# A change to a kernel

A Trainium2 kernel in raw Bass. Each change is traced through the code before it is run; then its result is given, and at the end why.

## The inputs

From the reference program:

~~~python
kernel_name = 'mk_gnn_resnorm_d4_gnn_r64_0cca1a'
~~~

The reference program's inputs, by name, type and shape:

~~~text
x: float32 [50000, 128]
src: int32 [25000]
dst: int32 [25000]
edge_type_9: int32 [25000]
edge_weight: float32 [25000]
L0_gnn_Wq: float32 [128, 128]
L0_gnn_bq: float32 [128]
L0_gnn_Wk: float32 [128, 128]
L0_gnn_bk: float32 [128]
L0_gnn_Wv: float32 [128, 128]
L0_gnn_bv: float32 [128]
L0_gnn_Ws: float32 [128, 128]
L0_gnn_bs: float32 [128]
L0_gnn_Wg: float32 [384, 1]
L0_gnn_bg: float32 [1]
L0_gnn_gamma: float32 [128]
L0_gnn_beta: float32 [128]
L0_gnn_alpha: float32 []
L1_gnn_pool_w: float32 [128, 128]
L1_gnn_pool_b: float32 [128]
L1_gnn_final_w: float32 [128, 256]
L1_gnn_final_b: float32 [128]
L2_gnn_W_msg: float32 [128, 128]
L2_gnn_b_msg: float32 [128]
L2_gnn_edge_embed: float32 [9, 128]
L2_gnn_W_ih: float32 [384, 128]
L2_gnn_W_hh: float32 [384, 128]
L2_gnn_b_ih: float32 [384]
L2_gnn_b_hh: float32 [384]
L3_gnn_W: float32 [2, 128, 128]
L3_gnn_att_src: float32 [2, 128]
L3_gnn_att_dst: float32 [2, 128]
L3_gnn_bias: float32 [2, 128]
L3_gnn_gamma: float32 [2, 128]
L3_gnn_beta: float32 [2, 128]
~~~

## The kernel

This version passes the check below. Parts that the changes do not touch are left out, as marked.

~~~python
from contextlib import ExitStack
import concourse.bass as bass
from concourse import mybir
F32 = mybir.dt.float32
BF16 = mybir.dt.bfloat16
I32 = mybir.dt.int32
ALU = mybir.AluOpType
ACT = mybir.ActivationFunctionType
P = 128
N_PASSES = 99
U = 8
BIG = 1e30
NO_ROW = 65536
PAD_DST = 60000
EPS = 1e-5
SLOPE = 0.2
class Step:
    def __init__(self, h, u):
        self.h, self.u = h, u
    def back(self, k):
        t = self.u - k
        return Step(self.h + t // U if t < 0 else self.h, t % U)
    @property
    def index(self):
        return self.h * U + self.u
    def exists(self, n):
        return not isinstance(self.h, int) or 0 <= self.index < n
class Signal:
    def __init__(self, sem, steps, before):
        self.sem, self.steps, self.before = sem, steps, before
    def at(self, step):
        return self.sem, step.h * U + (step.u + 1 + self.before)
    def end(self):
        return self.sem, self.before + self.steps
class DmaSignals:
    def __init__(self, sems, steps, dmas, before):
        self.sems, self.steps, self.unit, self.before = sems, steps, 16 * dmas, before
    def sem(self, step):
        return self.sems[step.u]
    def at(self, step):
        return self.sems[step.u], step.h * self.unit + (self.unit + self.before[step.u])
    def end(self):
        return [(s, self.before[u] + self.unit * ((self.steps - u + U - 1) // U)) for u, s in enumerate(self.sems)]
class Ring(list):
    def __getitem__(self, u):
        return list.__getitem__(self, u % len(self))
def run_steps(eng, n, lag, body, first=2):
    last = (n - 1) // U
    for j in range(first * U):
        body(Step(j // U, j % U))
    with eng.Fori(first, last) as h:
        for u in range(U):
            body(Step(h, u))
    for j in range(last * U, n + lag):
        body(Step(j // U, j % U))
def gnn_kernel(nc, x, src, dst, edge_type, edge_weight,
# ... lines 57 to 60 left out
    N, H = x.shape
    E = src.shape[0]
    HEADS = 4
    HEAD = H // HEADS
    TYPES = edge_embed.shape[0]
    L3 = W3.shape[0]
    EB = 512
    ET = EB // P
    EG = -(-E // EB)
    EPAD = EG * EB
    TILES = EPAD // P
    W0 = H + 2
    G = 4
    NB = -(-N // (G * P))
# ... lines 75 to 78 left out
    with ctx:
        def sb(name, shape, dt=F32):
            return ctx.enter_context(nc.sbuf_tensor(name, shape, dt))
        def ring(name, shape, depth, dt=F32):
            whole = sb(name, [shape[0], depth, *shape[1:]], dt)
            return Ring(whole[:, i] for i in range(depth))
        def sem(name):
            return ctx.enter_context(nc.semaphore(name))
        def dram(name, shape, dt=F32):
            return nc.dram_tensor(name, shape, dt, kind="Internal").ap()
# ... lines 89 to 97 left out
        psum = ctx.enter_context(nc.psum_tensor("psum", [P, 8, 512], F32))
# ... lines 99 to 105 left out
        one = sb("one", [P, P])
# ... lines 107 to 114 left out
        BQ, BK, BV, BS, BPOOL, WG, ASRC, ADST = 0, 1, 2, 3, 4, 5, 8, 10
# ... lines 116 to 155 left out
        def x_ring(kind):
            return x_in if kind == "n3" else x_deep
        n1 = ring("n1", [P, G, P], 4)
        n2 = ring("n2", [P, G, P], 4)
        n3 = ring("n3", [P, G, P], 2)
# ... lines 161 to 164 left out
        small = ring("small", [P, 16, G], 4)
        stats = ring("stats", [P, 2, G, 6], 2)
        mv = ring("mv", [P, 2, G, 2], 4)
        neg_mean = ring("neg_mean", [P, 2, G], 4)
        var_eps = ring("var_eps", [P, 2, G], 4)
# ... lines 170 to 189 left out
        NAMES = {
# ... lines 191 to 193 left out
            "e3": softmax_edges + "sloped h_projected",
            "n0": "turned copied product z gate gated mix stats mv scaled shifted act residual sum stats2 mv2 "
                  "moments rstd shift norm out",
            "n1": "turned copied product sum stats mv moments rstd shift out",
            "n2": "turned copied product gates rn npre n diff zd hn sum stats mv moments rstd shift out",
            "n3": "turned copied product sloped z top pair exp s0 s1 inv coef own xb y1 y2 stats mv moments rstd "
                  "shift norm scaled out",
        }
        DMAS = {
# ... lines 203 to 205 left out
            "e3": {"table": 2, "src": ET, "dst": ET, "scattered": ET},
            "n0": {"loaded": 2, "stored": 1}, "n1": {"loaded": 2, "stored": 1}, "n2": {"loaded": 2, "stored": 1},
            "n3": {"loaded": 2, "stored": 1},
        }
        passes = [("e0", 0), ("n0", 0), ("e1", 0), ("n1", 0), ("e2", 0), ("n2", 0)]
        for l in range(L3):
            passes += [("e3", l), ("n3", l)]
        sems, value = {}, {}
        def pass_signals(kind, turn):
            steps = EG if kind[0] == "e" else NB2 if kind == "n2" else NB
            names, dmas = NAMES[kind], dict(DMAS[kind])
            if kind == "n3" and turn == L3 - 1:
                names += " sum stats2 mv2 out2"
                dmas["res"] = 1
            powers = steps + {"n0": 5, "n1": 0, "n2": 1, "n3": 4}.get(kind, 0)
            found = {}
            for name in names.split():
                key = ("edge_" if kind[0] == "e" else "node_") + name
                if key not in sems:
                    sems[key], value[key] = sem(key), 0
                found[name] = Signal(sems[key], powers if name in ("moments", "rstd", "shift") else steps, value[key])
                value[key] += found[name].steps
            for name, n in dmas.items():
                key = ("edge_" if kind[0] == "e" else "node_") + name
                if key not in sems:
                    sems[key], value[key] = [sem(f"{key}{u}") for u in range(U)], [0] * U
                found[name] = DmaSignals(sems[key], steps, n, value[key])
                value[key] = [v for _, v in found[name].end()]
            return found
        LAG = {"n0": 6, "n1": 2, "n2": 3, "n3": 5}
        STORE = {"n0": 8, "n1": 5, "n2": 6, "n3": 8}
        S = {p: pass_signals(*p) for p in passes}
        PREP_LISTS, PREP_TABLE, PREP_TURNED, PREP_ALL = 1, 2, 3, 13
        N_WEIGHTS = 48
        x_of = {("e0", 0): x, ("n0", 0): (x, xa), ("e1", 0): xa, ("n1", 0): (xa, xb),
                ("e2", 0): xb, ("n2", 0): (xb, xa), ("e3", 0): xa, ("n3", 0): (xa, xb),
                ("e3", 1): xb, ("n3", 1): (xb, out)}
        def node_rows(a, step, g, nb, width):
            if isinstance(step.h, int):
                base = min(step.index * g * P, N - g * P)
            else:
                base = step.index * (g * P)
            flat = a.rearrange("n f -> (n f)")
            return flat[bass.ds(base * width, g * P * width)].rearrange("(p k) -> p k", p=P)
        def settled(eng):
            eng.sem_inc(s_settled, 1)
        block = ctx.enter_context(nc.Block())
        @block.sync
        def _(sp):
            n_w = [0]
            def load(to, frm):
                sp.dma_start(to, frm).then_inc(s_weights, 16)
                n_w[0] += 1
# ... lines 259 to 286 left out
            load(w_nat[:, HH:HH + 3, :], W_hh.rearrange("(c o) i -> o c i", c=3))
            load(w_nat[:, W3_T:W3_T + L3, :], W3.rearrange("l i o -> i l o"))
            for c, v in ((BQ, bq), (BK, bk), (BV, bv), (BS, bs), (BPOOL, pool_b)):
                load(cols[:, c:c + 1], v.unsqueeze(1))
            for c in range(3):
                load(cols[:, WG + c:WG + c + 1], Wg[c * P:(c + 1) * P, :])
            for l in range(L3):
                load(cols[:, ASRC + l:ASRC + l + 1], att_src[l].unsqueeze(1))
                load(cols[:, ADST + l:ADST + l + 1], att_dst[l].unsqueeze(1))
# ... lines 296 to 300 left out
            load(wide[:, BET0, :], beta0.partition_broadcast(P))
            for l in range(L3):
                load(wide[:, BIAS3 + l, :], bias3[l].partition_broadcast(P))
                load(wide[:, GAM3 + l, :], gamma3[l].partition_broadcast(P))
# ... lines 305 to 318 left out
                def body(step):
                    u = step.u
                    if step.back(4).exists(EG):
                        sp.wait_ge(*s["scattered"].at(step.back(4)))
                    settled(sp)
                    sp.dma_start(etab[u][:, :], edge_table[:, bass.ds(step.index * (4 * ET), 4 * ET)]
                                 ).then_inc(s["table"].sem(step), 16)
                    sp.dma_start(dstb[u][:, :], dst_pad[bass.ds(step.index * EB, EB + 1)].partition_broadcast(P)
                                 ).then_inc(s["table"].sem(step), 16)
                    if kind == "e2":
                        sp.dma_start(typeb[u][0:TYPES, :],
                                     type_pad[bass.ds(step.index * EB, EB)].partition_broadcast(TYPES)
                                     ).then_inc(s["table"].sem(step), 16)
                run_steps(sp, EG, 0, body)
            def node_moves(kind, turn):
# ... lines 334 to 342 left out
                def body(step):
                    if step.exists(nb):
                        u = step.u
                        if step.back(x_depth).exists(nb):
                            sp.wait_ge(*s[x_last].at(step.back(x_depth)))
                            settled(sp)
                        sp.dma_start(x_ring(kind)[u][:, 0:g, :].rearrange("p g f -> p (g f)"), node_rows(x_now, step, g, nb, H)
                                     ).then_inc(s["loaded"].sem(step), 16)
                        if step.back(4).exists(nb):
                            sp.wait_ge(*s[msg_last].at(step.back(4)))
                            settled(sp)
                        to = msg_in[u][:, 0:g, :] if w == W0 else msg_in[u][:, :, :].rearrange(
                            "p g f -> p (g f)")[:, 0:g * H]
                        if w == W0:
                            to = to.rearrange("p g f -> p (g f)")
                        sp.dma_start(to, node_rows(msgs, step, g, nb, w)).then_inc(s["loaded"].sem(step), 16)
                    late = step.back(3)
                    if out_sig == "out2" and late.exists(nb):
                        if late.back(4).exists(nb):
                            sp.wait_ge(*s["sum"].at(late.back(4)))
                            settled(sp)
                        sp.dma_start(x_res[late.u][:, :, :].rearrange("p g f -> p (g f)"),
                                     node_rows(xa, late, g, nb, H)).then_inc(s["res"].sem(late), 16)
                    done = step.back(STORE[kind])
                    if done.exists(nb):
                        sp.wait_ge(*s[out_sig].at(done))
                        if isinstance(done.h, int) and done.index == nb - 1:
                            sp.wait_ge(*s["stored"].at(done.back(1)))
                        settled(sp)
                        sp.dma_start(node_rows(x_new, done, g, nb, H),
                                     y_out[done.u][:, 0:g, :].rearrange("p g f -> p (g f)")
                                     ).then_inc(s["stored"].sem(done), 16)
# ... lines 375 to 380 left out
        def _(pool):
# ... lines 382 to 396 left out
            def edge_moves(kind, turn):
# ... lines 398 to 403 left out
                if kind != "e0":
                    before = passes[passes.index((kind, turn)) - 1]
                    for s_, v_ in S[before]["stored"].end():
                        pool.wait_ge(s_, v_)
                def body(step):
                    u = step.u
                    if step.exists(EG):
                        pool.wait_ge(*s["table"].at(step))
                        if step.back(4).exists(EG):
                            pool.wait_ge(*s["turned_src"].at(step.back(4)))
                        settled(pool)
                        for k in range(ET):
                            gp.indirect_dma_start(
                                out=x_src[u][:, k, :], out_offset=None, in_=x_now,
                                in_offset=bass.IndirectOffsetOnAxis(ap=etab[u][:, k:k + 1], axis=0),
                            ).then_inc(s["src"].sem(step), 16)
                        if kind in ("e0", "e3"):
                            if step.back(4).exists(EG):
                                pool.wait_ge(*s["turned_dst"].at(step.back(4)))
                            settled(pool)
                            for k in range(ET):
                                gp.indirect_dma_start(
                                    out=x_dst[u][:, k, :], out_offset=None, in_=x_now,
                                    in_offset=bass.IndirectOffsetOnAxis(ap=etab[u][:, ET + k:ET + k + 1], axis=0),
                                ).then_inc(s["dst"].sem(step), 16)
                    done = step.back(2)
                    if done.exists(EG):
                        pool.wait_ge(*s["copied"].at(done))
                        if kind == "e0" and isinstance(done.h, int) and done.index == 0:
                            pool.wait_ge(s_fill_att, 16 * 25)
                        settled(pool)
                        for k in range(ET):
                            rows_k = (row_out[done.u][:, k, :] if w == W0 else
                                      row_out[done.u][:, :, :].rearrange("p t f -> p (t f)")[:, k * H:(k + 1) * H])
                            gp.indirect_dma_start(
                                out=target,
                                out_offset=bass.IndirectOffsetOnAxis(ap=etab[done.u][:, 2 * ET + k:2 * ET + k + 1], axis=0),
                                in_=rows_k, in_offset=None, bounds_check=N - 1, oob_is_err=False,
                            ).then_inc(s["scattered"].sem(done), 16)
                run_steps(pool, EG, 2, body)
            def powers(s, step, first, second, nb, g):
                u = step.u
                one = step.back(first).exists(nb)
                two = second is not None and step.back(second).exists(nb)
                k = 1 if second is None else 2
                if one:
                    pool.wait_ge(*s["mv"].at(step.back(first)))
                if two:
                    pool.wait_ge(*s["mv2"].at(step.back(second)))
                settled(pool)
                gp.tensor_scalar(neg_mean[u][:, 0:k, 0:g], mv[u][:, 0:k, 0:g, 0], -1.0, None, ALU.mult)
                gp.tensor_scalar(var_eps[u][:, 0:k, 0:g], mv[u][:, 0:k, 0:g, 1], EPS, None, ALU.add
                                 ).then_inc(s["moments"].sem, 1)
                pool.wait_ge(*s["moments"].at(step))
                gp.tensor_tensor(rstd[u][:, 0:k, 0:g], var_eps[u][:, 0:k, 0:g], neg_half[:, 0:k, 0:g], ALU.pow
                                 ).then_inc(s["rstd"].sem, 1)
                pool.wait_ge(*s["rstd"].at(step))
                gp.tensor_tensor(shift[u][:, 0:k, 0:g], neg_mean[u][:, 0:k, 0:g], rstd[u][:, 0:k, 0:g], ALU.mult
                                 ).then_inc(s["shift"].sem, 1)
            def along(i):
                return wide[:, i, :].unsqueeze(1).broadcast_to([P, G, P])
            def node_0(turn):
                s = S["n0", 0]
                def body(step):
                    four, five = step.back(4), step.back(5)
                    if four.exists(NB):
                        pool.wait_ge(*s["norm"].at(four))
                        gp.tensor_tensor(n2[four.u], n2[four.u], along(GAM0), ALU.mult).then_inc(s["scaled"].sem, 1)
                    if five.exists(NB):
                        pool.wait_ge(*s["act"].at(five))
                        gp.tensor_tensor(n3[five.u % 2], n3[five.u % 2], x_deep[five.u], ALU.add
                                         ).then_inc(s["residual"].sem, 1)
                    powers(s, step, 2, 5, NB, G)
                pool.wait_ge(s_prep, PREP_ALL)
                run_steps(pool, NB, 5, body)
            def node_1(turn):
                s = S["n1", 0]
                run_steps(pool, NB, 0, lambda step: powers(s, step, 0, None, NB, G))
            def node_2(turn):
                s = S["n2", 0]
                def body(step):
                    one = step.back(1)
                    if one.exists(NB2):
                        pool.wait_ge(*s["n"].at(one))
                        pool.wait_ge(*s["diff"].at(one))
                        gp.tensor_tensor(n2[one.u][:, 0:G2, :], n2[one.u][:, 0:G2, :], x_deep[one.u][:, 0:G2, :], ALU.add
                                         ).then_inc(s["hn"].sem, 1)
                    powers(s, step, 1, None, NB2, G2)
                run_steps(pool, NB2, 1, body)
            def node_3(turn):
                s = S["n3", turn]
                final = turn == L3 - 1
                def body(step):
                    u = step.u
                    four = step.back(4)
                    if four.exists(NB):
                        pool.wait_ge(*s["norm"].at(four))
                        gp.tensor_tensor(n2[four.u], n2[four.u], along(GAM3 + turn), ALU.mult
                                         ).then_inc(s["scaled"].sem, 1)
                    if step.exists(NB):
                        pool.wait_ge(*s["loaded"].at(step))
                        gp.tensor_tensor(n1[u], x_in[u], along(BIAS3 + turn), ALU.add).then_inc(s["xb"].sem, 1)
                    powers(s, step, 2, 4 if final else None, NB, G)
                run_steps(pool, NB, 4, body)
            nodes = {"n0": node_0, "n1": node_1, "n2": node_2, "n3": node_3}
            for kind, turn in passes[:N_PASSES]:
                if kind[0] == "e":
                    edge_moves(kind, turn)
                else:
                    nodes[kind](turn)
        @block.tensor
        def _(pe):
            te = nc.tensor
# ... lines 517 to 528 left out
            te.matmul(banks[0][:, 0:1], wT[:, WS_T, :], gate_w[:, 0:1], start=True, stop=True)
            for l in range(L3):
                te.matmul(banks[0][:, 1 + l:2 + l], wT[:, W3_T + l, :], cols[:, ASRC + l:ASRC + l + 1],
                          start=True, stop=True)
                te.matmul(banks[0][:, 1 + L3 + l:2 + L3 + l], wT[:, W3_T + l, :], cols[:, ADST + l:ADST + l + 1],
                          start=True, stop=True)
            te.matmul(banks[0][:, 5:6], bs_wide[:, :], gate_w[:, 0:1], start=True, stop=True).then_inc(s_turned, 1)
            pe.wait_ge(s_prep, PREP_ALL)
            def turn_edges(s, step, turn, which, bank, rows_in, ready, s_ready):
                pe.wait_ge(*ready)
                if step.back(1).exists(EG):
                    pe.wait_ge(*s["copied_" + which].at(step.back(1)))
                for k in range(ET):
                    last = te.transpose(banks[bank][:, k * P:(k + 1) * P], rows_in[:, k, :], ident[:, :])
                last.then_inc(s_ready.sem, 1)
# ... lines 544 to 629 left out
            def node(kind, turn):
# ... lines 631 to 649 left out
                def products_of(now):
# ... lines 651 to 653 left out
                    if two.exists(nb):
                        pe.wait_ge(*s[{"n0": "gated", "n1": "sum", "n2": "npre", "n3": "own"}[kind]].at(two))
                    if kind == "n0":
                        te.matmul(banks[2 + d][:, :], ones_bf[:, :], split[:, 0, :], start=True, stop=True)
# ... lines 658 to 689 left out
                def body(step):
                    turn_rows(step)
                    if step.back(1).exists(nb):
                        products_of(step.back(1))
# ... lines 694 to 697 left out
        def _(act):
            sc = nc.scalar
            def fill(a, w, tile_, signal, j):
                v = a.rearrange("(p q) w -> p (q w)", p=80)
                act.dma_start(v[:, bass.ds(j * (25 * w), 25 * w)], tile_).then_inc(signal, 16)
# ... lines 703 to 707 left out
            def edge(kind, turn):
                s = S[kind, turn]
                def body(step):
                    d = step.u % 2
                    two, before = step.back(2), step.back(1)
                    last_step = isinstance(step.h, int) and step.index == EG - 1
                    if kind == "e0" and step.exists(EG) and (step.u % 2 == 1 or last_step):
                        fill(msg_rows, H, zeros_msg[:, :], s_fill_msg, step.h * (U // 2) + step.u // 2)
                    if step.exists(EG):
                        act.wait_ge(*s["turned_src"].at(step))
                        if two.exists(EG):
                            act.wait_ge(*s["h_projected" if kind == "e3" else "projected"].at(two))
                        sc.copy(srcT[d][:, :], banks[0][:, :]).then_inc(s["copied_src"].sem, 1)
                        if kind in ("e0", "e3"):
                            act.wait_ge(*s["turned_dst"].at(step))
                            sc.copy(dstT[d][:, :], banks[1][:, :]).then_inc(s["copied_dst"].sem, 1)
                        act.wait_ge(*s["projected"].at(step))
                        if kind == "e0":
                            if two.exists(EG):
                                act.wait_ge(*s["prod"].at(two))
                            sc.activation(e2[d][:, :], banks[2][:, :], ACT.Identity, bias=cols[:, BQ:BQ + 1]
                                          ).then_inc(s["q"].sem, 1)
                        elif kind == "e1":
                            if two.exists(EG):
                                act.wait_ge(*s["acc"].at(two))
                            sc.activation(e1[d][:, :], banks[2][:, :], ACT.Relu, bias=cols[:, BPOOL:BPOOL + 1]
                                          ).then_inc(s["act"].sem, 1)
                        elif kind == "e3":
                            if two.exists(EG):
                                act.wait_ge(*s["d1"].at(two))
                            sc.mul(e1[d][:, :], banks[5][:, :], SLOPE).then_inc(s["sloped"].sem, 1)
                    if before.exists(EG) and kind != "e0":
                        v = before.u
                        act.wait_ge(*s["rows"].at(before))
                        if before.back(4).exists(EG):
                            act.wait_ge(*s["scattered"].at(before.back(4)))
                        if kind == "e3":
                            last = sc.copy(row_out[v], row_banks[:, :, 0:W0])
                        else:
                            last = sc.copy(row_out[v][:, :, :].rearrange("p t f -> p (t f)")[:, 0:EB], banks[6][:, :])
                        last.then_inc(s["copied"].sem, 1)
                    if step.exists(EG) and kind in ("e0", "e3"):
                        act.wait_ge(*s["d1"].at(step))
                        act.wait_ge(*s["d0"].at(step))
                        if two.exists(EG):
                            act.wait_ge(*s["acc"].at(two))
                        sc.activation(expd[d][:, :, :], pair[d][:, :, :], ACT.Exp).then_inc(s["exp"].sem, 1)
                run_steps(act, EG, 1, body)
            def node(kind, turn):
                s = S[kind, turn]
                g, nb = (G2, NB2) if kind == "n2" else (G, NB)
                final = turn == L3 - 1
                def normalise(block, computed, v, to, stat, sig):
                    act.wait_ge(*s["shift"].at(computed))
                    c = computed.u
                    for k in range(g):
                        last = sc.activation(to[:, k, :], v[:, k, :], ACT.Identity,
                                             scale=rstd[c][:, stat, k:k + 1], bias=shift[c][:, stat, k:k + 1])
                    last.then_inc(s[sig].sem, 1)
                def turned_x(step):
                    act.wait_ge(*s["turned"].at(step))
                    if step.back(2).exists(nb):
                        act.wait_ge(*s["product"].at(step.back(2)))
                    sc.copy(xT[step.u % 2][:, :], banks[step.u % 2][:, :]).then_inc(s["copied"].sem, 1)
                def first_norm(step):
                    mid = step.back(3)
                    if mid.exists(nb):
                        if kind == "n3" and final and mid.back(4).exists(nb):
                            act.wait_ge(*s["out2"].at(mid.back(4)))
                        if kind == "n0" and mid.back(4).exists(nb):
                            act.wait_ge(*s["out"].at(mid.back(4)))
                        normalise(mid, step.back(1), n1[mid.u], n2[mid.u], 0, "norm")
                def last_norm(step):
                    end = step.back(LAG[kind])
                    if end.exists(nb):
                        if end.back(4).exists(nb):
                            act.wait_ge(*s["stored"].at(end.back(4)))
                        computed = {"n0": 1, "n1": 2, "n2": 2, "n3": 1}[kind]
                        normalise(end, step.back(computed), (n1 if kind == "n1" else n2)[end.u], y_out[end.u],
                                  1 if kind in ("n0", "n3") else 0, "out2" if kind == "n3" else "out")
                def body(step):
                    now = step.back(1)
                    u, d = now.u, now.u % 2
                    if kind == "n0":
                        if step.exists(nb):
                            turned_x(step)
                        if now.exists(nb):
                            act.wait_ge(*s["z"].at(now))
                            sc.activation(small[u][:, 1, :], small[u][:, 0, :], ACT.Sigmoid, bias=scal[:, 2:3]
                                          ).then_inc(s["gate"].sem, 1)
                        if now.exists(nb):
                            act.wait_ge(*s["gate"].at(now))
                            for k in range(g):
                                last = sc.activation(n1[u][:, k, :], banks[2 + d][:, k * P:(k + 1) * P], ACT.Copy,
                                                     scale=small[u][:, 1, k:k + 1])
                            last.then_inc(s["gated"].sem, 1)
                        first_norm(step)
                        last_norm(step)
                    elif kind == "n1":
                        if step.exists(nb):
                            turned_x(step)
                        last_norm(step)
                    elif kind == "n2":
                        if step.exists(nb):
                            turned_x(step)
                        if now.exists(nb):
                            act.wait_ge(*s["product"].at(now))
                            if now.back(2).exists(nb):
                                act.wait_ge(*s["zd"].at(now.back(2)))
                            sc.activation(gates[d].rearrange("p k a f -> p k (a f)"),
                                          psum[:, 2 + 2 * d:4 + 2 * d, H:3 * H], ACT.Sigmoid
                                          ).then_inc(s["gates"].sem, 1)
                            act.wait_ge(*s["npre"].at(now))
                            sc.activation(n2[u][:, 0:g, :], n1[u][:, 0:g, :], ACT.Tanh).then_inc(s["n"].sem, 1)
                        last_norm(step)
                    else:
                        if now.exists(nb):
                            act.wait_ge(*s["pair"].at(now))
                            sc.activation(small[u][:, 4:6, :], small[u][:, 2:4, :], ACT.Exp).then_inc(s["exp"].sem, 1)
                        if step.exists(nb):
                            turned_x(step)
                        first_norm(step)
                        if now.exists(nb):
                            act.wait_ge(*s["coef"].at(now))
                            if now.back(2).exists(nb):
                                act.wait_ge(*s["y2"].at(now.back(2)))
                            for k in range(g):
                                last = sc.activation(n3[d][:, k, :], banks[2 + d][:, k * P:(k + 1) * P], ACT.Copy,
                                                     scale=small[u][:, 14, k:k + 1])
                            last.then_inc(s["own"].sem, 1)
                        if final:
                            last_norm(step)
                run_steps(act, nb, 3 if kind == "n3" and not final else LAG[kind], body)
            for kind, turn in passes[:N_PASSES]:
                (edge if kind[0] == "e" else node)(kind, turn)
        @block.vector
        def _(dve):
            ve = nc.vector
            prep = [0]
            def step_done(ins, at=None):
                prep[0] += 1
                ins.then_inc(s_prep, 1)
                dve.wait_ge(s_prep, prep[0])
                assert at is None or prep[0] == at, prep[0]
            ve.memset(rows[:, 2:4, :], 0.0).then_inc(s_const, 1)
            ve.memset(ones_bf[:, :], 1.0)
# ... lines 854 to 859 left out
            for u in range(4):
                ve.memset(mv[u], 1.0)
            ve.memset(gate_heads[:, :], 0.0)
            ve.memset(head_first[:, :], 0.0)
# ... lines 864 to 871 left out
            def linked(ins):
                chain[0] += 1
                ins.then_inc(s_list_steps, 1)
                dve.wait_ge(s_list_steps, chain[0])
# ... lines 876 to 878 left out
            for p, i in halves:
                linked(ve.tensor_tensor(lists_f[p, 2, i, :], lists_f[p, 1, i, :], lists_f[p, 2, i, :], ALU.is_equal))
                linked(ve.scalar_tensor_tensor(lists_f[p, 2, i, :], lists_f[p, 2, i, :], float(NO_ROW),
                                               lists_f[p, 1, i, :], ALU.mult, ALU.add))
                linked(ve.tensor_scalar(lists_f[p, 1, i, :], lists_f[p, 1, i, :], float(N - 1), None, ALU.min))
            step_done(ve.memset(one[:, :], 1.0), PREP_LISTS)
            dve.wait_ge(s_turned, 1)
# ... lines 886 to 921 left out
            def edge(kind, turn):
# ... lines 923 to 938 left out
                def body(step):
# ... lines 940 to 1034 left out
                        dve.wait_ge(*s["acc"].at(before))
                    ve.tensor_tensor_scan(acc[d][:, :], expd[d][:, 0, :], (e1 if kind == "e0" else e2)[d][:, :],
                                          0.0 if first else acc[o][:, EB - 1:EB], ALU.mult, ALU.add
                                          ).then_inc(s["acc"].sem, 1)
                run_steps(dve, EG, 1 if kind == "e0" else 0, body)
            def row_stats(block, v, stat, g, sig):
                for k in range(g):
                    last = ve.bn_stats(stats[block.u % 2][:, stat, k, :], v[:, k, :])
                last.then_inc(sig.sem, 1)
            def moments(block, step, stat, g, stats_sig, sig):
                dve.wait_ge(*stats_sig.at(block))
                settled(dve)
                for k in range(g):
                    last = ve.bn_aggr(mv[step.u][:, stat, k, :], stats[block.u % 2][:, stat, k, :])
                last.then_inc(sig.sem, 1)
            def along(i):
                return wide[:, i, :].unsqueeze(1).broadcast_to([P, G, P])
            def node_0(turn):
                s = S["n0", 0]
                def body(step):
                    two, four, five = step.back(2), step.back(4), step.back(5)
                    if two.exists(NB):
                        dve.wait_ge(*s["gated"].at(two))
                        ve.tensor_tensor(n1[two.u], n1[two.u], msg_in[two.u][:, :, 0:H], ALU.add
                                         ).then_inc(s["mix"].sem, 1)
                    if two.exists(NB):
                        dve.wait_ge(*s["mix"].at(two))
                        row_stats(two, n1[two.u], 0, G, s["stats"])
                    if four.exists(NB):
                        dve.wait_ge(*s["scaled"].at(four))
                        ve.tensor_tensor(n2[four.u], n2[four.u], along(BET0), ALU.add).then_inc(s["shifted"].sem, 1)
                    if two.exists(NB):
                        moments(two, step, 0, G, s["stats"], s["mv"])
                    if five.exists(NB):
                        dve.wait_ge(*s["residual"].at(five))
                        ve.scalar_tensor_tensor(n2[five.u], n2[five.u], 0.0, n3[five.u % 2],
                                                ALU.max, ALU.add).then_inc(s["sum"].sem, 1)
                    if four.exists(NB):
                        dve.wait_ge(*s["shifted"].at(four))
                        if four.back(2).exists(NB):
                            dve.wait_ge(*s["sum"].at(four.back(2)))
                        ve.tensor_scalar(n3[four.u % 2], n2[four.u], 0.0, scal[:, 0:1], ALU.min, ALU.mult
                                         ).then_inc(s["act"].sem, 1)
                    if five.exists(NB):
                        dve.wait_ge(*s["sum"].at(five))
                        row_stats(five, n2[five.u], 1, G, s["stats2"])
                        moments(five, step, 1, G, s["stats2"], s["mv2"])
                    if step.exists(NB):
                        dve.wait_ge(*s["loaded"].at(step))
                        dve.wait_ge(*s["product"].at(step))
                        ve.tensor_tensor(small[step.u][:, 0, :], banks[4 + step.u % 2][:, 0:G],
                                         msg_in[step.u][:, :, H], ALU.add).then_inc(s["z"].sem, 1)
                run_steps(dve, NB, 5, body)
            def node_1(turn):
                s = S["n1", 0]
                def body(step):
                    u, d = step.u, step.u % 2
                    dve.wait_ge(*s["product"].at(step))
                    if step.back(4).exists(NB):
                        dve.wait_ge(*s["out"].at(step.back(4)))
                    ve.scalar_tensor_tensor(n1[u].rearrange("p g f -> p (g f)"), banks[2 + d], 0.0,
                                            x_deep[u].rearrange("p g f -> p (g f)"), ALU.max, ALU.add
                                            ).then_inc(s["sum"].sem, 1)
                    dve.wait_ge(*s["sum"].at(step))
                    row_stats(step, n1[u], 0, G, s["stats"])
                    moments(step, step, 0, G, s["stats"], s["mv"])
                run_steps(dve, NB, 0, body)
            def node_2(turn):
                s = S["n2", 0]
                g = G2
                def body(step):
                    u, d = step.u, step.u % 2
                    if step.exists(NB2):
                        gate_banks = psum[:, 2 + 2 * d:4 + 2 * d, :]
                        dve.wait_ge(*s["gates"].at(step))
                        ve.tensor_tensor(n1[u][:, 0:g, :], gates[d][:, :, 0, :], gate_banks[:, :, 3 * H:4 * H], ALU.mult
                                         ).then_inc(s["rn"].sem, 1)
                        dve.wait_ge(*s["rn"].at(step))
                        ve.tensor_tensor(n1[u][:, 0:g, :], n1[u][:, 0:g, :], gate_banks[:, :, 0:H], ALU.add
                                         ).then_inc(s["npre"].sem, 1)
                    one = step.back(1)
                    if one.exists(NB2):
                        v, e = one.u, one.u % 2
                        dve.wait_ge(*s["n"].at(one))
                        ve.tensor_tensor(n3[e][:, 0:g, :], x_deep[v][:, 0:g, :], n2[v][:, 0:g, :], ALU.subtract
                                         ).then_inc(s["diff"].sem, 1)
                        dve.wait_ge(*s["diff"].at(one))
                        ve.tensor_tensor(n3[e][:, 0:g, :], n3[e][:, 0:g, :], gates[e][:, :, 1, :], ALU.mult
                                         ).then_inc(s["zd"].sem, 1)
                        dve.wait_ge(*s["zd"].at(one))
                        dve.wait_ge(*s["hn"].at(one))
                        ve.tensor_tensor(n2[v][:, 0:g, :], n2[v][:, 0:g, :], n3[e][:, 0:g, :], ALU.add
                                         ).then_inc(s["sum"].sem, 1)
                        dve.wait_ge(*s["sum"].at(one))
                        row_stats(one, n2[v], 0, g, s["stats"])
                        moments(one, step, 0, g, s["stats"], s["mv"])
                run_steps(dve, NB2, 1, body)
            def node_3(turn):
                s = S["n3", turn]
                final = turn == L3 - 1
                def body(step):
                    one, two, four = (step.back(k) for k in (1, 2, 4))
                    sm1, sm, dots = small[one.u], small[step.u], banks[4 + step.u % 2][:, 0:G]
                    edge_top = msg_in[step.u][:, :, H + 1]
                    if two.exists(NB):
                        dve.wait_ge(*s["own"].at(two))
                        dve.wait_ge(*s["y1"].at(two))
                        ve.tensor_tensor(n1[two.u], n1[two.u], n3[two.u % 2], ALU.add).then_inc(s["y2"].sem, 1)
                    if one.exists(NB):
                        dve.wait_ge(*s["exp"].at(one))
                        ve.tensor_tensor(sm1[:, 6, :], sm1[:, 4, :], msg_in[one.u][:, :, H], ALU.mult
                                         ).then_inc(s["s0"].sem, 1)
                    if two.exists(NB):
                        dve.wait_ge(*s["y2"].at(two))
                        row_stats(two, n1[two.u], 0, G, s["stats"])
                    if one.exists(NB):
                        dve.wait_ge(*s["s0"].at(one))
                        ve.tensor_tensor(sm1[:, 7, :], sm1[:, 6, :], sm1[:, 5, :], ALU.add).then_inc(s["s1"].sem, 1)
                    if four.exists(NB):
                        dve.wait_ge(*s["scaled"].at(four))
                        if not final and four.back(4).exists(NB):
                            dve.wait_ge(*s["stored"].at(four.back(4)))
                        ve.tensor_tensor(n2[four.u] if final else y_out[four.u], n2[four.u], along(BET3 + turn),
                                         ALU.add).then_inc(s["out"].sem, 1)
                    if one.exists(NB):
                        dve.wait_ge(*s["s1"].at(one))
                        ve.reciprocal(sm1[:, 12, :], sm1[:, 7, :]).then_inc(s["inv"].sem, 1)
                    if two.exists(NB):
                        moments(two, step, 0, G, s["stats"], s["mv"])
                    if one.exists(NB):
                        dve.wait_ge(*s["inv"].at(one))
                        ve.tensor_tensor(sm1[:, 13, :], sm1[:, 4, :], sm1[:, 12, :], ALU.mult)
                        ve.tensor_tensor(sm1[:, 14, :], sm1[:, 5, :], sm1[:, 12, :], ALU.mult
                                         ).then_inc(s["coef"].sem, 1)
                    if step.exists(NB):
                        dve.wait_ge(*s["loaded"].at(step))
                        dve.wait_ge(*s["product"].at(step))
                        ve.tensor_scalar(sm[:, 15, :], dots, SLOPE, None, ALU.mult).then_inc(s["sloped"].sem, 1)
                    if final and four.exists(NB):
                        dve.wait_ge(*s["res"].at(four))
                        dve.wait_ge(*s["out"].at(four))
                        ve.tensor_tensor(n2[four.u], n2[four.u], x_res[four.u], ALU.add).then_inc(s["sum"].sem, 1)
                    if step.exists(NB):
                        dve.wait_ge(*s["sloped"].at(step))
                        ve.tensor_tensor(sm[:, 0, :], sm[:, 15, :], dots, ALU.max).then_inc(s["z"].sem, 1)
                    def message(tiles):
                        for k in tiles:
                            last = ve.scalar_tensor_tensor(n1[one.u][:, k, :], msg_in[one.u][:, k, 0:H],
                                                           sm1[:, 13, k:k + 1], n1[one.u][:, k, :],
                                                           ALU.mult, ALU.add)
                        return last
# ... lines 1186 to 1190 left out
                        dve.wait_ge(*s["z"].at(step))
                        ve.tensor_tensor(sm[:, 1, :], sm[:, 0, :], edge_top, ALU.max).then_inc(s["top"].sem, 1)
                    if one.exists(NB):
                        message(range(G // 2, G)).then_inc(s["y1"].sem, 1)
                    if step.exists(NB):
                        dve.wait_ge(*s["top"].at(step))
                        ve.tensor_tensor(sm[:, 2, :], edge_top, sm[:, 1, :], ALU.subtract)
                        ve.tensor_tensor(sm[:, 3, :], sm[:, 0, :], sm[:, 1, :], ALU.subtract
                                         ).then_inc(s["pair"].sem, 1)
                    if final and four.exists(NB):
                        dve.wait_ge(*s["sum"].at(four))
                        row_stats(four, n2[four.u], 1, G, s["stats2"])
                        moments(four, step, 1, G, s["stats2"], s["mv2"])
                run_steps(dve, NB, 4, body)
            nodes = {"n0": node_0, "n1": node_1, "n2": node_2, "n3": node_3}
            for kind, turn in passes[:N_PASSES]:
                if kind[0] == "e":
                    edge(kind, turn)
                else:
                    nodes[kind](turn)
_INS = ['x', 'src', 'dst', 'edge_type_9', 'edge_weight',
        'L0_gnn_Wq', 'L0_gnn_bq', 'L0_gnn_Wk', 'L0_gnn_bk', 'L0_gnn_Wv', 'L0_gnn_bv', 'L0_gnn_Ws', 'L0_gnn_bs',
        'L0_gnn_Wg', 'L0_gnn_bg', 'L0_gnn_gamma', 'L0_gnn_beta', 'L0_gnn_alpha',
# ... lines 1214 to 1216 left out
def kernel(**inputs):
# ... lines 1218 to 1223 left out
    for name in _INS:
        a = np.ascontiguousarray(inputs[name])
        arrays[f"in_{name}"] = a
        args.append(nc.dram_tensor(f"in_{name}", a.shape, _mybir.dt.from_np(a.dtype), kind="ExternalInput").ap())
    out = nc.dram_tensor("out_x", inputs["x"].shape, _mybir.dt.float32, kind="ExternalOutput").ap()
# ... lines 1229 to 1232 left out
~~~

## The check

Each version is built for the chip and then run in the instruction-level simulator with its race detector on. The run must end, and the outputs must be finite and agree with the reference within bounds. A version can fail by a data race, a semaphore race, a deadlock, NaN or inf, wrong values, a read of memory that it has not written, or a refusal by the build. The simulator fills memory that was never written with NaN and refuses most reads of bytes that still belong to an earlier tile.

## Change 1, to the kernel above

~~~diff
--- before.py
+++ after.py
@@ -217,7 +217,7 @@
             if kind == "n3" and turn == L3 - 1:
                 names += " sum stats2 mv2 out2"
                 dmas["res"] = 1
-            powers = steps + {"n0": 5, "n1": 0, "n2": 1, "n3": 4}.get(kind, 0)
+            powers = steps + {"n0": 6, "n1": 0, "n2": 1, "n3": 5 if turn == L3 - 1 else 4}.get(kind, 0)
             found = {}
             for name in names.split():
                 key = ("edge_" if kind[0] == "e" else "node_") + name
@@ -232,8 +232,8 @@
                 found[name] = DmaSignals(sems[key], steps, n, value[key])
                 value[key] = [v for _, v in found[name].end()]
             return found
-        LAG = {"n0": 6, "n1": 2, "n2": 3, "n3": 5}
-        STORE = {"n0": 8, "n1": 5, "n2": 6, "n3": 8}
+        LAG = {"n0": 7, "n1": 2, "n2": 3, "n3": 6}
+        STORE = {"n0": 9, "n1": 5, "n2": 6, "n3": 9}
         S = {p: pass_signals(*p) for p in passes}
         PREP_LISTS, PREP_TABLE, PREP_TURNED, PREP_ALL = 1, 2, 3, 13
         N_WEIGHTS = 48
@@ -473,9 +473,9 @@
                         pool.wait_ge(*s["act"].at(five))
                         gp.tensor_tensor(n3[five.u % 2], n3[five.u % 2], x_deep[five.u], ALU.add
                                          ).then_inc(s["residual"].sem, 1)
-                    powers(s, step, 2, 5, NB, G)
+                    powers(s, step, 2, 6, NB, G)
                 pool.wait_ge(s_prep, PREP_ALL)
-                run_steps(pool, NB, 5, body)
+                run_steps(pool, NB, 6, body)
             def node_1(turn):
                 s = S["n1", 0]
                 run_steps(pool, NB, 0, lambda step: powers(s, step, 0, None, NB, G))
@@ -503,8 +503,8 @@
                     if step.exists(NB):
                         pool.wait_ge(*s["loaded"].at(step))
                         gp.tensor_tensor(n1[u], x_in[u], along(BIAS3 + turn), ALU.add).then_inc(s["xb"].sem, 1)
-                    powers(s, step, 2, 4 if final else None, NB, G)
-                run_steps(pool, NB, 4, body)
+                    powers(s, step, 2, 5 if final else None, NB, G)
+                run_steps(pool, NB, 5 if final else 4, body)
             nodes = {"n0": node_0, "n1": node_1, "n2": node_2, "n3": node_3}
             for kind, turn in passes[:N_PASSES]:
                 if kind[0] == "e":
@@ -801,8 +801,8 @@
                                 last = sc.activation(n1[u][:, k, :], banks[2 + d][:, k * P:(k + 1) * P], ACT.Copy,
                                                      scale=small[u][:, 1, k:k + 1])
                             last.then_inc(s["gated"].sem, 1)
+                        last_norm(step)
                         first_norm(step)
-                        last_norm(step)
                     elif kind == "n1":
                         if step.exists(nb):
                             turned_x(step)
@@ -821,11 +821,11 @@
                             sc.activation(n2[u][:, 0:g, :], n1[u][:, 0:g, :], ACT.Tanh).then_inc(s["n"].sem, 1)
                         last_norm(step)
                     else:
+                        if step.exists(nb):
+                            turned_x(step)
                         if now.exists(nb):
                             act.wait_ge(*s["pair"].at(now))
                             sc.activation(small[u][:, 4:6, :], small[u][:, 2:4, :], ACT.Exp).then_inc(s["exp"].sem, 1)
-                        if step.exists(nb):
-                            turned_x(step)
                         first_norm(step)
                         if now.exists(nb):
                             act.wait_ge(*s["coef"].at(now))
@@ -1052,19 +1052,24 @@
             def node_0(turn):
                 s = S["n0", 0]
                 def body(step):
-                    two, four, five = step.back(2), step.back(4), step.back(5)
+                    two, four, five, six = (step.back(k) for k in (2, 4, 5, 6))
                     if two.exists(NB):
                         dve.wait_ge(*s["gated"].at(two))
                         ve.tensor_tensor(n1[two.u], n1[two.u], msg_in[two.u][:, :, 0:H], ALU.add
                                          ).then_inc(s["mix"].sem, 1)
+                    if six.exists(NB):
+                        dve.wait_ge(*s["sum"].at(six))
+                        row_stats(six, n2[six.u], 1, G, s["stats2"])
                     if two.exists(NB):
                         dve.wait_ge(*s["mix"].at(two))
                         row_stats(two, n1[two.u], 0, G, s["stats"])
+                    if six.exists(NB):
+                        moments(six, step, 1, G, s["stats2"], s["mv2"])
+                    if two.exists(NB):
+                        moments(two, step, 0, G, s["stats"], s["mv"])
                     if four.exists(NB):
                         dve.wait_ge(*s["scaled"].at(four))
                         ve.tensor_tensor(n2[four.u], n2[four.u], along(BET0), ALU.add).then_inc(s["shifted"].sem, 1)
-                    if two.exists(NB):
-                        moments(two, step, 0, G, s["stats"], s["mv"])
                     if five.exists(NB):
                         dve.wait_ge(*s["residual"].at(five))
                         ve.scalar_tensor_tensor(n2[five.u], n2[five.u], 0.0, n3[five.u % 2],
@@ -1075,16 +1080,12 @@
                             dve.wait_ge(*s["sum"].at(four.back(2)))
                         ve.tensor_scalar(n3[four.u % 2], n2[four.u], 0.0, scal[:, 0:1], ALU.min, ALU.mult
                                          ).then_inc(s["act"].sem, 1)
-                    if five.exists(NB):
-                        dve.wait_ge(*s["sum"].at(five))
-                        row_stats(five, n2[five.u], 1, G, s["stats2"])
-                        moments(five, step, 1, G, s["stats2"], s["mv2"])
                     if step.exists(NB):
                         dve.wait_ge(*s["loaded"].at(step))
                         dve.wait_ge(*s["product"].at(step))
                         ve.tensor_tensor(small[step.u][:, 0, :], banks[4 + step.u % 2][:, 0:G],
                                          msg_in[step.u][:, :, H], ALU.add).then_inc(s["z"].sem, 1)
-                run_steps(dve, NB, 5, body)
+                run_steps(dve, NB, 6, body)
             def node_1(turn):
                 s = S["n1", 0]
                 def body(step):
@@ -1133,7 +1134,7 @@
                 s = S["n3", turn]
                 final = turn == L3 - 1
                 def body(step):
-                    one, two, four = (step.back(k) for k in (1, 2, 4))
+                    one, two, four, five = (step.back(k) for k in (1, 2, 4, 5))
                     sm1, sm, dots = small[one.u], small[step.u], banks[4 + step.u % 2][:, 0:G]
                     edge_top = msg_in[step.u][:, :, H + 1]
                     if two.exists(NB):
@@ -1144,12 +1145,19 @@
                         dve.wait_ge(*s["exp"].at(one))
                         ve.tensor_tensor(sm1[:, 6, :], sm1[:, 4, :], msg_in[one.u][:, :, H], ALU.mult
                                          ).then_inc(s["s0"].sem, 1)
+                    if final and five.exists(NB):
+                        dve.wait_ge(*s["sum"].at(five))
+                        row_stats(five, n2[five.u], 1, G, s["stats2"])
                     if two.exists(NB):
                         dve.wait_ge(*s["y2"].at(two))
                         row_stats(two, n1[two.u], 0, G, s["stats"])
                     if one.exists(NB):
                         dve.wait_ge(*s["s0"].at(one))
                         ve.tensor_tensor(sm1[:, 7, :], sm1[:, 6, :], sm1[:, 5, :], ALU.add).then_inc(s["s1"].sem, 1)
+                    if final and five.exists(NB):
+                        moments(five, step, 1, G, s["stats2"], s["mv2"])
+                    if two.exists(NB):
+                        moments(two, step, 0, G, s["stats"], s["mv"])
                     if four.exists(NB):
                         dve.wait_ge(*s["scaled"].at(four))
                         if not final and four.back(4).exists(NB):
@@ -1159,8 +1167,6 @@
                     if one.exists(NB):
                         dve.wait_ge(*s["s1"].at(one))
                         ve.reciprocal(sm1[:, 12, :], sm1[:, 7, :]).then_inc(s["inv"].sem, 1)
-                    if two.exists(NB):
-                        moments(two, step, 0, G, s["stats"], s["mv"])
                     if one.exists(NB):
                         dve.wait_ge(*s["inv"].at(one))
                         ve.tensor_tensor(sm1[:, 13, :], sm1[:, 4, :], sm1[:, 12, :], ALU.mult)
@@ -1197,11 +1203,7 @@
                         ve.tensor_tensor(sm[:, 2, :], edge_top, sm[:, 1, :], ALU.subtract)
                         ve.tensor_tensor(sm[:, 3, :], sm[:, 0, :], sm[:, 1, :], ALU.subtract
                                          ).then_inc(s["pair"].sem, 1)
-                    if final and four.exists(NB):
-                        dve.wait_ge(*s["sum"].at(four))
-                        row_stats(four, n2[four.u], 1, G, s["stats2"])
-                        moments(four, step, 1, G, s["stats2"], s["mv2"])
-                run_steps(dve, NB, 4, body)
+                run_steps(dve, NB, 5 if final else 4, body)
             nodes = {"n0": node_0, "n1": node_1, "n2": node_2, "n3": node_3}
             for kind, turn in passes[:N_PASSES]:
                 if kind[0] == "e":
~~~

### Trace

1. The hunks in order.
   - `powers` count: n0 +6, final n3 +5. Touches the `moments`, `rstd` and `shift` totals.
   - `LAG` and `STORE`: n0 7/9, n3 6/9.
   - Pool `node_0`: second stage 6, tail 6. Touches `mv`, `neg_mean`, `var_eps`, `rstd`, `shift`.
   - Pool `node_3`: second stage 5 when final, tail 5.
   - ACT n0: `last_norm` now precedes `first_norm`. Touches `n2`, `y_out`, `rstd`, `shift`.
   - ACT n3: `turned_x` now precedes the Exp.
   - DVE `node_0`: the stat-1 work moves to block `six`, and both `moments` calls move above the wait on `scaled`. Touches `stats` (depth 2), `mv` (depth 4), `n2`.
   - DVE `node_3`: the same movement with `five`; its stat-1 work is final only.

2. Counts. Pool in n0 runs steps 0..NB+5, which is NB+6 increments of `shift`, equal to `steps + 6`. ACT's last step is NB+6 and it waits on `step.back(1)` = NB+5, value base+NB+6. Final n3: Pool runs NB+5 steps, and ACT's last step NB+5 waits for step NB+4. Non-final n3 keeps +4, with Pool tail 4 and ACT tail 3. All three agree.

3. Does the delayed stage pair the right blocks? Block b in n0: `sum` at DVE b+5, `stats2` and `mv2` at DVE b+6 into `mv[(b+6)%4]`. Pool `powers` at step b+6 waits for `mv2` at b, and ACT `last_norm` at step b+7 reads `rstd[b+6]`. With b=0, step 6 writes slot 2 and ACT step 7 reads slot 2. Final n3: `mv2` at b+5, ACT at b+6. Both pairings are consistent.

4. Is `n2` overwritten early? In n0, ACT step 7 runs `last_norm(0)`, then `first_norm` for block 4 into slot 0 after `act.wait_ge(*s["out"].at(mid.back(4)))`. The needed increment comes from the instruction before it, so the swapped order is required here and present. DVE `row_stats(0)` on `n2[0]` at step 6 precedes `mv2`, `shift` and therefore `out`. In final n3, block 0 is last read at ACT step 6 and slot 0 is rewritten at step 7 after `out2(0)`. The slot survives in both.

5. Is there a cycle?
   - DVE step t in n0 needs `gated(t-2)` (ACT t-1), `scaled(t-4)` and `residual(t-5)` (Pool t, ahead of its `powers`), and `sum(t-6)` (own step t-1).
   - Pool t needs `norm(t-4)` (ACT t-1), `act(t-5)` (DVE t-1), `mv` and `mv2` (DVE t, now early in the step).
   - ACT t-1 needs `shift` at t-2.
   - Each of these edges goes backward or to an earlier point of the same step.
   - ACT at step s waits for `stored(s-11)`, made at SP step s-2. That store needs `out(s-11)`, from ACT s-4.
   - Non-final n3: DVE t waits for `stored(t-8)`, issued at SP step t+1 after the loads for t+1. Their `msg_last` wait names block t-3, whose `y1` is issued at DVE t-2. The names `msg_last` and `x_last`, and the SP tail, are set in left-out lines of `node_moves`.
   
   No cycle shows in the printed edges.

6. ACT n3 order: `turned_x(s)` needs `turned(s)` and `product(s-2)`. PE issues `turn_rows(s)` before `products_of(s-1)`, and that product leads to `pair(s-1)`. Taking `turned_x` first follows PE's own order. The inner waits of `turn_rows` are left out.

7. Are `rstd` and `shift` reused safely at the tail? Pool step NB+5 writes the slot of step NB+1, read by ACT at NB+2. Pool step NB+3 has waited for `norm(NB-1)`, issued at ACT NB+2 after that step's `last_norm`, so the queue's order covers both readers. For final n3, Pool NB+4 reuses the slot of step NB, read at ACT NB+1, again behind `norm(NB-1)`. Depths of these two rings are in left-out lines; four is the depth of their inputs.

8. `stats`, depth 2: the stat-1 slot of block b is read by `moments` at DVE b+6 and rewritten at b+8. Between them, DVE b+7 waits for `scaled(b+3)`, which Pool issues at step b+7 after `powers(b+6)` waited for `mv2(b)`. At the tail `residual(NB-1)` at DVE NB+4 does the same work. Closed.

9. `mv`, depth 4: who orders Pool's read of a slot before DVE's rewrite four steps later? Steady state, t=12: `moments` writes `mv[0]`, last read by Pool `powers(8)`. DVE step 11 waited for `scaled(7)`, issued by Pool at step 11 after `powers(10)`. Ordered.

10. The first trips of n0 differ. Pool's step 0 calls `powers(s, step, 2, 6, NB, G)` with neither block existing, so there is no `mv` wait. Yet it still executes `gp.tensor_scalar(neg_mean[u][:, 0:k, 0:g], mv[u][:, 0:k, 0:g, 0], ...)` and the `var_eps` line, with k=2. It reads both halves of `mv[0]`. DVE step 4 has `two` = 2 and runs `ve.bn_aggr(mv[step.u][:, stat, k, :], ...)` with `step.u` = 4, ring slot 0, stat 0. These are the same bytes: a read on Pool and a write on DVE. Before the change, `dve.wait_ge(*s["scaled"].at(four))` for block 0 stood ahead of that `moments` call. Pool issues `scaled(0)` at step 4 after `powers(0)` to `powers(3)`. After the change the call stands ahead of that wait.

11. Does another wait order them?
    - DVE steps 0..4 up to the write wait for `gated(0..2)`, `mix`, `loaded(0..3)`, `product(0..3)` and `stats`.
    - `gated(2)` is issued at ACT step 3 ahead of `first_norm(0)`, ACT's first wait on `shift`. ACT has learned nothing of Pool's `powers` by then.
    - Its predecessors `gate(2)` and `z(2)` lead to DVE and PE. PE's printed wait in n0 is `gated`.
    - `loaded` is from SP. Edge-pass scatters precede Pool's entry to n0, so their completion says nothing about `powers(0)`.
    - `settled(dve)` only increments.
    - Pool's own first outputs to DVE are `scaled(0)` at step 4 and `residual(0)` at step 5.

    No printed chain leads from the read in `powers(0)` to the write at DVE step 4. The engines synchronize only through semaphores, as the Trainium skill's architecture page ("The Big Picture") says. Some waits of PE's `node` and SP's `node_moves` are left out; those printed name no Pool power signal.

12. Does the same happen in later slots or in n3? n0 step 5 writes slot 1 after step 4's `scaled(0)` wait, so it is ordered. The stat-1 write begins at step 6, also behind it. In n3, DVE step 4 has waited for `y1(2)`, which accumulates onto `n1` written by Pool's `xb(2)`, issued after `powers(0)` and `powers(1)`. The `xb` wait sits in left-out lines of `node_3`. The fault is confined to n0's start.

13. Values: in actual timing Pool's `powers(0)` needs only prep and its queue, so it likely runs long before DVE step 4. What it computes feeds no block anyway. The outputs would stay right, and the fault shows only as an unordered pair.

14. Forecast: counts, pairing, `n2` reuse and the wait graph hold. The first fault met should be the unordered pair on `mv[0]`, Pool step 0 read against DVE step 4 write in n0, reported by the race detector as a data race. The doubt left is an unseen ordering edge, or a detector that judges by timing overlap.

Verdict before the run: it fails with a data race (chance of passing: 27 in 100).

### Result

The version failed with a data race.

~~~text
RaceCondition: Single-core race (core 0)
WRITE(mv) without proper synchronization with prior op READ(mv) which is Pool instruction #604, but this WRITE is only synchronized with Pool instructions through #15.
Prior Instruction I-4357 :  PL TensorScalarPtr out=[dt.float32@neg_mean_set:[[32, 128], [1, 8]]] in=[dt.float32@mv_set:[[64, 128], [2, 8]], -1] op0=AluOpType.mult reverse0=False op1=AluOpType.bypass reverse1=False apply_transpose=False is_tensor_scalar_addr=False is_scalar_tensor_tensor=False is_tensor_tensor_scan=False negate_second_output=False 
[cut]
~~~

## Trying a fix

Step 10 found it: the cut message's READ(mv), Pool #604, fits the two-half `neg_mean` read; DVE's unnamed WRITE knows Pool only through #15. The early stat-0 `moments` needs a wait on `shift` four steps back. Final n3 likely has this through `xb`.

~~~diff
--- before.py
+++ after.py
@@ -1066,4 +1066,6 @@
                     if six.exists(NB):
                         moments(six, step, 1, G, s["stats2"], s["mv2"])
+                    if four.exists(NB):
+                        dve.wait_ge(*s["shift"].at(four))
                     if two.exists(NB):
                         moments(two, step, 0, G, s["stats"], s["mv"])
~~~

At DVE step 4 the wait covers Pool's `shift` from step 0, which follows both reads of `mv[0]`, so the rewrite is ordered. Later stat-1 writes stand behind earlier `scaled` waits. Pool step t-4 needs nothing from DVE step t, so no cycle is added, and no count changes. The remaining risk is a second fault in the final n3 or in the left-out PE and SP lines. Chance of passing: 85 in 100.

The patched version passed the check.

The run confirms that the `shift` wait cures the reported race; the patched version was not run on a chip. It keeps the early `moments` calls. The wait stands in every step with a block `four`, though the printed code needs it only at step 4; there DVE can no longer run ahead of Pool's `shift` of step 0. The remark on final n3 and `xb` guessed at left-out lines; no wait was added there.

## Why change 1 failed

The rule, from the message: a write needs a semaphore path, direct or through other engines, from every earlier read of the same bytes by another engine. Before the change, the `scaled` wait ahead of `moments` supplied it.

On a chip the values would survive: by the code, the results of `powers(0)` are used by no block and are rewritten at Pool step 4. This is not run.

The trace in hindsight. The forecast was right, and step 10 decided it. Step 11 then looked for another ordering path and found none in print. Step 12's claim that n3 is safe rested on the left-out wait for `xb`; steps 5, 6, 7 and 11 also leaned partly on left-out lines. The result settles step 11's doubt about an unseen ordering edge, and step 14's doubt that the detector might judge by timing overlap.

To carry over. When a write to a ring slot is moved above a wait, check which earlier reads of that slot the wait ordered, including warm-up trips where the reader runs with no block and no wait of its own.
